# Raw-Bass fused block for four batches: LayerNorm, 16-head causal attention with RoPE and QK-norm, output projection, FP8-quantised FFN, all hand-synchronised

A Trainium2 kernel in raw Bass, reviewed for correctness before it was run.

## The reference

~~~python
import numpy as np
import jax
import jax.numpy as jnp
def _softmax(x, axis=-1):
    return jax.nn.softmax(x, axis=axis)
def _gelu(x):
    return jax.nn.gelu(x, approximate=True)
def _silu(x):
    return jax.nn.silu(x)
def _sigmoid(x):
    return jax.nn.sigmoid(x)
def _layernorm(x, axis=-1, eps=1e-05):
    m = jnp.mean(x, axis=axis, keepdims=True)
    v = jnp.var(x, axis=axis, keepdims=True)
    return (x - m) / jnp.sqrt(v + eps)
def _scatter_add(tgt, idx, src, axis=0):
    return tgt.at[idx].add(src)
def _segment_sum(src, seg, n):
    return jax.ops.segment_sum(src, seg, n)
kernel_name = 'mk_seq_preln_d1_jaxref_r4_cd75f1'
def setup_inputs(seed: int=0):
    np.random.seed(seed)
    _w = jnp.asarray
    def _L0_attn_setup():
        import jax, jax.numpy as jnp
        import numpy as np
        B, N, H = (1, 1024, 512)
        NH, HD = (16, H // 16)
        WINDOW = 1024
        EPS = 1e-06
        THETA = 10000.0
        NEG = -1e+30
        def rmsnorm(x, w):
            var = jnp.mean(jnp.square(x.astype(jnp.float32)), axis=-1, keepdims=True)
            return (x * jax.lax.rsqrt(var + EPS)).astype(w.dtype) * w
        def rotate_half(x):
            x1, x2 = (x[..., :x.shape[-1] // 2], x[..., x.shape[-1] // 2:])
            return jnp.concatenate((-x2, x1), axis=-1)
        key = jax.random.key(seed)
        k1, k2, k3 = jax.random.split(key, 3)
        x = jax.random.normal(k1, (B, N, H), dtype=jnp.float32)
        w_qkv = jax.random.normal(k2, (H, 3 * H), dtype=jnp.float32) * (1.0 / np.sqrt(H))
        w_out = jax.random.normal(k3, (H, H), dtype=jnp.float32) * (1.0 / np.sqrt(H))
        q_gamma = jnp.ones((HD,), dtype=jnp.float32)
        k_gamma = jnp.ones((HD,), dtype=jnp.float32)
        return {'x': x, 'w_qkv': w_qkv, 'w_out': w_out, 'q_gamma': q_gamma, 'k_gamma': k_gamma}
    _L0_attn_in = _L0_attn_setup()
    def _L0_ffn_setup():
        import jax, jax.numpy as jnp
        import numpy as np
        BLOCK = 128
        MAXVAL = 448.0
        def _quant_dequant(x_flat):
            xb = x_flat.reshape(-1, BLOCK)
            s = jnp.max(jnp.abs(xb), axis=1, keepdims=True) / MAXVAL
            q = (xb / s).astype(jnp.float8_e4m3fn)
            return (q.astype(jnp.float32) * s).reshape(x_flat.shape)
        key = jax.random.key(seed)
        k1, k2 = jax.random.split(key)
        B, T, D, OUT = (4, 1024, 512, 512)
        x = jax.random.normal(k1, (B, T, D), dtype=jnp.float32)
        limit = float(np.sqrt(6.0 / (D + OUT)))
        weight = jax.random.uniform(k2, (OUT, D), minval=-limit, maxval=limit, dtype=jnp.float32)
        return {'x': x, 'weight': weight}
    _L0_ffn_in = _L0_ffn_setup()
    _d = {'L0_attn_x': _L0_attn_in['x'], 'L0_attn_w_qkv': _L0_attn_in['w_qkv'], 'L0_attn_w_out': _L0_attn_in['w_out'], 'L0_attn_q_gamma': _L0_attn_in['q_gamma'], 'L0_attn_k_gamma': _L0_attn_in['k_gamma'], 'L0_ffn_weight': _L0_ffn_in['weight']}
    _x0 = _d['L0_attn_x']
    _d['L0_attn_x'] = jax.random.normal(jax.random.fold_in(jax.random.key(seed), 1), (4, 512, 512), dtype=_x0.dtype)
    del _x0
    return _d
def reference(L0_attn_x, L0_attn_w_qkv, L0_attn_w_out, L0_attn_q_gamma, L0_attn_k_gamma, L0_ffn_weight):
    def _L0_attn_ref(x, w_qkv, w_out, q_gamma, k_gamma):
        import jax, jax.numpy as jnp
        import numpy as np
        B, N, H = (1, 1024, 512)
        NH, HD = (16, H // 16)
        WINDOW = 1024
        EPS = 1e-06
        THETA = 10000.0
        NEG = -1e+30
        def rmsnorm(x, w):
            var = jnp.mean(jnp.square(x.astype(jnp.float32)), axis=-1, keepdims=True)
            return (x * jax.lax.rsqrt(var + EPS)).astype(w.dtype) * w
        def rotate_half(x):
            x1, x2 = (x[..., :x.shape[-1] // 2], x[..., x.shape[-1] // 2:])
            return jnp.concatenate((-x2, x1), axis=-1)
        b, n, _ = x.shape
        qkv = jnp.einsum('bnh,hm->bnm', x, w_qkv)
        q, k, v = jnp.split(qkv, 3, axis=-1)
        q = q.reshape(b, n, NH, HD).transpose(0, 2, 1, 3)
        k = k.reshape(b, n, NH, HD).transpose(0, 2, 1, 3)
        v = v.reshape(b, n, NH, HD).transpose(0, 2, 1, 3)
        q = rmsnorm(q, q_gamma)
        k = rmsnorm(k, k_gamma)
        inv_freq = 1.0 / THETA ** (jnp.arange(0, HD, 2, dtype=jnp.float32) / HD)
        t = jnp.arange(n, dtype=jnp.float32)
        freqs = t[:, None] * inv_freq[None, :]
        emb = jnp.concatenate((freqs, freqs), axis=-1)
        cos = jnp.cos(emb)[None, None, :, :]
        sin = jnp.sin(emb)[None, None, :, :]
        q = q * cos + rotate_half(q) * sin
        k = k * cos + rotate_half(k) * sin
        kv_len = k.shape[-2]
        q_idx = jnp.arange(n)[:, None] + (kv_len - n)
        k_idx = jnp.arange(kv_len)[None, :]
        mask = (q_idx >= k_idx) & (q_idx - k_idx <= WINDOW)
        scores = jnp.einsum('bhqd,bhkd->bhqk', q, k) / np.sqrt(HD)
        scores = jnp.where(mask[None, None, :, :], scores, NEG)
        attn = jax.nn.softmax(scores, axis=-1)
        out = jnp.einsum('bhqk,bhkd->bhqd', attn, v)
        out = out.transpose(0, 2, 1, 3).reshape(b, n, H)
        return jnp.einsum('bnh,hm->bnm', out, w_out)
    def _L0_ffn_ref(x, weight):
        import jax, jax.numpy as jnp
        import numpy as np
        BLOCK = 128
        MAXVAL = 448.0
        def _quant_dequant(x_flat):
            xb = x_flat.reshape(-1, BLOCK)
            s = jnp.max(jnp.abs(xb), axis=1, keepdims=True) / MAXVAL
            q = (xb / s).astype(jnp.float8_e4m3fn)
            return (q.astype(jnp.float32) * s).reshape(x_flat.shape)
        B, T, D = x.shape
        x_deq = _quant_dequant(x.reshape(-1)).reshape(B * T, D)
        w_deq = _quant_dequant(weight.reshape(-1)).reshape(weight.shape)
        out = x_deq @ w_deq.T
        return out.reshape(B, T, -1)
    x = L0_attn_x
    x = x + _L0_attn_ref(_layernorm(x, axis=-1), L0_attn_w_qkv, L0_attn_w_out, L0_attn_q_gamma, L0_attn_k_gamma)
    x = x + _L0_ffn_ref(_layernorm(x, axis=-1), L0_ffn_weight)
    return x
_drawn_inputs = setup_inputs
def setup_inputs(seed=0):
    import zlib
    import numpy as np
    out = dict(_drawn_inputs(seed))
    spreads = {'L0_attn_q_gamma': (1.0, 0.2), 'L0_attn_k_gamma': (1.0, 0.551)}
    factors = {}
    for name, (base, spread) in spreads.items():
        noise = np.random.default_rng([zlib.crc32(name.encode()), seed]).standard_normal(out[name].shape)
        drawn = base * np.exp(spread * noise) if base else spread * noise
        out[name] = jnp.asarray(drawn.astype(out[name].dtype))
    for name, factor in factors.items():
        out[name] = (out[name] * factor).astype(out[name].dtype)
    return out
~~~

## The kernel

A first version; none has passed the check yet.

The kernel runs the whole pre-norm block on one core in hand-written engine streams, with head group `s+1` projected and rotated while group `s` is in softmax, and the previous batch's output projection and FFN filling the gaps. Float32 accuracy comes from float32r hi/lo splits, stacked along the contraction for the scores. A first score pass gives the row maxima; a second, transposed pass folds in the negated maximum as an extra contraction row, so the exponentials feed the value matmul directly. FP8 rounding is done arithmetically with exponent masks, and a runtime loop covers the middle batches.

~~~python
from contextlib import ExitStack
import numpy as np
import concourse.bass as bass
from concourse import mybir
ALU = mybir.AluOpType
ACT = mybir.ActivationFunctionType
AX = mybir.AxisListType
F32 = mybir.dt.float32
F32R = mybir.dt.float32r
BF16 = mybir.dt.bfloat16
I32 = mybir.dt.int32
P = 128
B, N, D = 4, 512, 512
HD = 32
HALF = HD // 2
HG = P // HD
G = D // P
TT = N // P
QKV_G = 3 * P
SPLIT_ROWS = 3 * HD
SHIFT_ROW = SPLIT_ROWS
LN_EPS = 1e-5
RMS_EPS = 1e-6
THETA = 10000.0
NEG = -1e30
FP8_MAX = 448.0
FP8_MIN_NORMAL = 2.0 ** -6
ROUND_4BIT = 1.5 * 2.0 ** 20
EXPONENT_BITS = 0x7F800000
SM_SCALE = 1.0 / float(np.sqrt(HD))
S_UNITS = ([(0, (0, 1, 2, 3))] + [(1, (0, 1)), (1, (2, 3))]
           + [(2, (j,)) for j in range(HG)] + [(3, (j,)) for j in range(HG)])
NS = len(S_UNITS)
ST_UNITS = ([[(j, 0, 0)] for j in range(HG)]
            + [[(j, 1, 0), (j, 3, N - P)] for j in range(HG)]
            + [[(j, 2, 0), (j + 1, 2, N // 2)] for j in (0, 2)])
NST = len(ST_UNITS)
STACKS = 6 * HG
SLOTS = {0: [], 1: [0], 2: [1], 3: [2, 3]}
QUANTS = {0: [0], 1: [1], 2: [2, 3], 3: []}
QC = 8
def rope_tables():
    inv = (np.float32(1.0) / np.power(np.float32(THETA), np.arange(0, HD, 2, dtype=np.float32) / np.float32(HD),
                                      dtype=np.float32)).astype(np.float32)
    freqs = (np.arange(N, dtype=np.float32)[:, None] * inv[None, :]).astype(np.float32)
    cos, sin = np.cos(freqs.astype(np.float64)), np.sin(freqs.astype(np.float64))
    both = np.stack([np.concatenate([cos, cos], 1), np.concatenate([-sin, sin], 1)], 0).astype(np.float32)
    return np.ascontiguousarray(both.reshape(2, TT, P, HD).transpose(2, 0, 1, 3))
def build_program(nc, x, w_qkv, w_out, q_gamma, k_gamma, w_ffn, rope, out):
    with ExitStack() as ctx:
        def sb(name, shape, dt=F32):
            return ctx.enter_context(nc.sbuf_tensor(name, shape, dt))
        def ps(name, shape, dt=F32):
            return ctx.enter_context(nc.psum_tensor(name, shape, dt))
        def sem(name):
            return ctx.enter_context(nc.semaphore(name))
        wqkv_hi = sb("wqkv_hi", [P, G, 3 * D], F32R)
        wqkv_lo = sb("wqkv_lo", [P, G, 3 * D], F32R)
        wout_hi = sb("wout_hi", [P, G, D], F32R)
        wout_lo = sb("wout_lo", [P, G, D], F32R)
        wffn_hi = sb("wffn_hi", [P, G, D], F32R)
        wffn_lo = sb("wffn_lo", [P, G, D], F32R)
        ident = sb("ident", [P, P])
        ident_bf = sb("ident_bf", [P, P], BF16)
        mask_q = sb("mask_q", [P, P], BF16)
        mask_k = sb("mask_k", [P, P], BF16)
        ones = sb("ones", [P, HD])
        wait_v = sb("wait_v", [P, 1])
        wait_p = sb("wait_p", [P, 1])
        half_neg = sb("half_neg", [P, 2 * HG * TT])
        table = sb("table", [P, 2, TT, HD])
        gamma = sb("gamma", [P, 2, HD])
        rope_c = sb("rope_c", [P, 2, TT, HD])
        rope_s = sb("rope_s", [P, 2, TT, HD])
        xh = sb("xh", [P, TT, D])
        ln_st = sb("ln_st", [P, TT, 6])
        ln_mv = sb("ln_mv", [P, TT, 2])
        ln_var = sb("ln_var", [P, TT])
        ln_rs = sb("ln_rs", [P, TT])
        hT_hi = sb("hT_hi", [P, TT, G, P], F32R)
        hT_lo = sb("hT_lo", [P, TT, G, P], F32R)
        qkv = sb("qkv", [P, 2, TT, QKV_G])
        rot = sb("rot", [P, TT, 2 * P])
        tmp = sb("tmp", [P, TT, 2 * P])
        ss = sb("ss", [P, 2 * HG * TT])
        ssv = sb("ssv", [P, 2 * HG * TT])
        rs = sb("rs", [P, 2 * HG * TT])
        qkT_hi = sb("qkT_hi", [P, 2, N], F32R)
        qkT_lo = sb("qkT_lo", [P, 2, N], F32R)
        q_stack = sb("q_stack", [P, HG, N], F32R)
        k_stack = sb("k_stack", [P, HG, N], F32R)
        rowmax = sb("rowmax", [P, 2, HG * TT])
        negmax = sb("negmax", [HG * TT, P], F32R)
        prob = sb("prob", [P, NST, N])
        den_t = sb("den_t", [P, N])
        den_r = sb("den_r", [P, N // HD])
        att = sb("att", [P, N])
        attT_hi = sb("attT_hi", [P, G, N], F32R)
        attT_lo = sb("attT_lo", [P, G, N], F32R)
        x1 = sb("x1", [P, TT, D])
        f_st = sb("f_st", [P, 6])
        f_mv = sb("f_mv", [P, 2])
        f_var = sb("f_var", [P, 1])
        f_rs = sb("f_rs", [P, 1])
        amax = sb("amax", [P, G])
        scl = sb("scl", [P, 2, G])
        rscl = sb("rscl", [P, G])
        y = sb("y", [P, D])
        mag = sb("mag", [P, D])
        q8 = sb("q8", [P, 2, D], BF16)
        q8T = sb("q8T", [P, G, P], F32R)
        acc = sb("acc", [P, 2, D])
        gp = [ps(f"gp{i}", [P, 512]) for i in range(2)]
        sp_ = [ps(f"sp{i}", [P, 512]) for i in range(2)]
        tp = [ps(f"tp{i}", [P, 512]) for i in range(2)]
        pv = ps("pv", [P, 512])
        dn = ps("dn", [P, 512])
        s_wload = [sem(f"w_loaded{i}") for i in range(G)]
        s_tload = sem("tables_loaded")
        s_const = sem("constants_ready")
        s_pool_c = sem("constants_step")
        s_const_v = sem("vector_constants_ready")
        s_fold = sem("tables_folded")
        s_whi = sem("wqkv_hi_ready")
        s_wlo = sem("wqkv_lo_ready")
        s_wout_ld = sem("wout_loaded")
        s_wout_hi = sem("wout_hi_ready")
        s_wout_lo = sem("wout_lo_ready")
        s_wffn_ld = sem("wffn_loaded")
        s_wq = sem("wffn_quant_step")
        s_wq_T = sem("wffn_transposed")
        s_wffn_hi = sem("wffn_hi_ready")
        s_wffn_lo = sem("wffn_lo_ready")
        s_x = sem("x_loaded")
        s_st = sem("ln_stats")
        s_mv = sem("ln_moments")
        s_var = sem("ln_var_eps")
        s_rs = sem("ln_rstd")
        s_h = sem("h_ready")
        s_hT = sem("h_transposed")
        s_hT_hi = sem("hT_hi_ready")
        s_hT_lo = sem("hT_lo_ready")
        s_qkv = sem("qkv_done")
        s_raw = sem("qkv_copied")
        s_sq = sem("squares_ready")
        s_ss = sem("square_sums")
        s_ssv = sem("mean_squares")
        s_rrs = sem("head_rstd")
        s_cos = sem("cos_part")
        s_sin = sem("sin_part")
        s_rsum = sem("rotated")
        s_rope = sem("qk_ready")
        s_qkT = sem("qk_transposed")
        s_qk_hi = sem("qkT_hi_ready")
        s_qk_lo = sem("qkT_lo_ready")
        s_stack = sem("stack_loaded")
        s_S = sem("scores_done")
        s_max = sem("rowmax_ready")
        s_mT = sem("rowmax_transposed")
        s_mneg = sem("negmax_ready")
        s_m = sem("shift_loaded")
        s_T = sem("t_scores_done")
        s_exp = sem("exp_done")
        s_pv = sem("pv_done")
        s_dt = sem("den_transposed")
        s_dr = sem("den_reciprocal")
        s_db = sem("den_broadcast")
        s_att = sem("att_ready")
        s_att_hi = sem("attT_hi_ready")
        s_att_lo = sem("attT_lo_ready")
        s_x1l = sem("residual_loaded")
        s_op = sem("out_proj_done")
        s_x1 = sem("x1_ready")
        s_fst = sem("ffn_ln_step")
        s_frs = sem("ffn_rstd")
        s_q = sem("quant_step")
        s_qT = sem("q8_transposed")
        s_qTc = sem("q8T_ready")
        s_ff = sem("ffn_done")
        s_acc = sem("acc_step")
        s_out = sem("out_stored")
        wq_stage = [prob[:, 3 * i:3 * i + 3, :].rearrange("p a n -> p (a n)") for i in range(3)]
        wq_stage.append(x1[:, 0:3, :].rearrange("p a n -> p (a n)"))
        def f(ap):
            return ap.bitcast(F32)
        def batches(eng, body):
            body(0, True, False)
            with eng.Fori(1, B - 1) as b:
                body(b, False, False)
            body(B - 1, False, True)
        block = ctx.enter_context(nc.Block())
        @block.sync
        def _(q):
            x_t = x.rearrange("b (t p) d -> b p t d", p=P)
            out_t = out.rearrange("b (t p) d -> b t p d", p=P)
            def load_x(b):
                q.dma_start(xh[:], x_t[bass.ds(b, 1)].rearrange("o p t d -> p (o t) d")).then_inc(s_x, 16)
            def stack(s):
                if not (isinstance(s, int) and s == 0):
                    q.wait_ge(s_T, NST * s)
                for i, (dst, part) in enumerate(((q_stack, (qkT_hi, qkT_hi, qkT_lo)),
                                                 (k_stack, (qkT_hi, qkT_lo, qkT_hi)))):
                    q.wait_ge(s_qk_lo, 2 * s + i + 1)
                    for r in range(3):
                        for j in range(HG):
                            q.dma_start(f(dst[r * HD:(r + 1) * HD, j, :]),
                                        f(part[r][j * HD:(j + 1) * HD, i, :])).then_inc(s_stack, 16)
            def store(p, tiles):
                for t in tiles:
                    q.wait_ge(s_acc, G * (4 * p + t + 1))
                    q.dma_start(out_t[bass.ds(p, 1), t].rearrange("o p d -> p (o d)"),
                                acc[:, t % 2, :]).then_inc(s_out, 16)
            q.dma_start(xh[:], x_t[0]).then_inc(s_x, 16)
            for i in range(G):
                q.dma_start(wq_stage[i], w_qkv[i * P:(i + 1) * P, :]).then_inc(s_wload[i], 16)
            q.dma_start(table[:], rope).then_inc(s_tload, 16)
            q.dma_start(gamma[:, 0, :], q_gamma.rearrange("(o n) -> o n", o=1).to_broadcast([P, HD])).then_inc(s_tload, 16)
            q.dma_start(gamma[:, 1, :], k_gamma.rearrange("(o n) -> o n", o=1).to_broadcast([P, HD])).then_inc(s_tload, 16)
            stack(0)
            q.wait_ge(s_wlo, G)
            q.dma_start(x1[:], w_out.rearrange("(g p) n -> p g n", p=P)).then_inc(s_wout_ld, 16)
            def body(b, first, last):
                for hg in range(G):
                    s = 4 * b + hg
                    if hg == 0 and not last:
                        q.wait_ge(s_hT, TT * (b + 1))
                        load_x(b + 1)
                    q.wait_ge(s_mneg, s + 1)
                    q.dma_start(f(q_stack[SHIFT_ROW:SHIFT_ROW + 1, :, :]),
                                f(negmax[:])).then_inc(s_m, 16)
                    if first and hg == 0:
                        q.wait_ge(s_wout_lo, 1)
                        q.dma_start(x1[:], w_ffn.rearrange("(t p) n -> p t n", p=P)).then_inc(s_wffn_ld, 16)
                    if not first:
                        store(b - 1, SLOTS[hg])
                    if hg == 3:
                        if first:
                            q.wait_ge(s_wq_T, G)
                        else:
                            q.wait_ge(s_acc, G * TT * b)
                        q.dma_start(x1[:], x_t[bass.ds(b, 1)].rearrange("o p t d -> p (o t) d")).then_inc(s_x1l, 16)
                    if not (last and hg == 3):
                        stack(s + 1)
            batches(q, body)
            store(B - 1, range(TT))
            q.wait_ge(s_out, 16 * (2 + B * TT))
        @block.tensor
        def _(pe):
            def split_product(dst, a_hi, a_lo, w_hi, w_lo, n):
                for i in range(n):
                    pe.matmul(dst, a_hi(i), w_hi(i), start=(i == 0), stop=False)
                    pe.matmul(dst, a_hi(i), w_lo(i), start=False, stop=False)
                    mm = pe.matmul(dst, a_lo(i), w_hi(i), start=False, stop=(i == n - 1))
                return mm
            def banks_free(s):
                pe.wait_ge(s_mneg, s + 1)
                pe.wait_ge(s_raw, min(TT * (s + 2), TT * G * B) if isinstance(s, int) else TT * (s + 2))
            def transpose_h(b, t):
                pe.wait_ge(s_h, TT * b + t + 1)
                if t >= 2:
                    pe.wait_ge(s_hT_lo, TT * b + t - 1)
                for g in range(G):
                    mm = pe.transpose(gp[t % 2][:, g * P:(g + 1) * P], xh[:, t, g * P:(g + 1) * P], ident[:])
                mm.then_inc(s_hT, 1)
            def project(s, b, hg, t):
                pe.wait_ge(s_hT_lo, TT * b + t + 1)
                if t >= 2:
                    pe.wait_ge(s_raw, TT * s + t - 1)
                else:
                    if isinstance(s, int) and s == 0:
                        pe.wait_ge(s_hT_lo, TT - 1 + t)
                    else:
                        pe.wait_ge(s_qk_lo, 2 * (s - 1) + 1 + t)
                def w(part):
                    def cols(i):
                        return part[:, i, :].rearrange("p (c n) -> p c n", c=3)[:, :, hg * P:(hg + 1) * P]
                    return cols
                split_product(gp[t % 2][:, 0:QKV_G], lambda i: hT_hi[:, t, i, :], lambda i: hT_lo[:, t, i, :],
                              w(wqkv_hi), w(wqkv_lo), G).then_inc(s_qkv, 1)
            def transpose_qk(s):
                pe.wait_ge(s_rope, s + 1)
                for i in range(2):
                    for t in range(TT):
                        mm = pe.transpose(gp[i][:, t * P:(t + 1) * P], rot[:, t, i * P:(i + 1) * P], ident[:])
                    mm.then_inc(s_qkT, 1)
            def scores(s, hg, u):
                t, heads = S_UNITS[u]
                if u == 0:
                    pe.wait_ge(s_stack, 16 * STACKS * (s + 1))
                if not (isinstance(s, int) and s == 0 and u < 2):
                    pe.wait_ge(s_max, NS * s + u - 1)
                bank = sp_[(NS * hg + u) % 2]
                width = (t + 1) * P
                for i, j in enumerate(heads):
                    lo = i * width
                    pe.matmul(bank[:, lo + t * P:lo + width], ident_bf[:], mask_q[:], start=True, stop=False,
                              skip_group_check=True)
                    mm = pe.matmul(bank[:, lo:lo + width], q_stack[0:SPLIT_ROWS, j, t * P:(t + 1) * P],
                                   k_stack[0:SPLIT_ROWS, j, 0:width], start=False, stop=True,
                                   skip_group_check=True)
                mm.then_inc(s_S, 1)
            def transpose_max(s, hg, after_qkv):
                pe.wait_ge(s_max, NS * (s + 1))
                if after_qkv:
                    pe.wait_ge(s_raw, TT * (s + 1) + 3)
                else:
                    pe.wait_ge(s_qk_lo, 2 * s + 2)
                pe.transpose(gp[0][0:HG * TT, 0:P], rowmax[:, hg % 2, :], ident[:]).then_inc(s_mT, 1)
            def t_scores(s, v):
                if v == 0:
                    pe.wait_ge(s_m, 16 * (s + 1))
                if not (isinstance(s, int) and s == 0 and v < 2):
                    pe.wait_ge(s_exp, NST * s + v - 1)
                bank = tp[v % 2]
                for j, kt, lo in ST_UNITS[v]:
                    width = N - kt * P
                    pe.matmul(bank[:, lo:lo + P], ident_bf[:], mask_k[:], start=True, stop=False,
                              skip_group_check=True)
                    mm = pe.matmul(bank[:, lo:lo + width], k_stack[0:SHIFT_ROW + 1, j, kt * P:(kt + 1) * P],
                                   q_stack[0:SHIFT_ROW + 1, j, kt * P:N], start=False, stop=True,
                                   skip_group_check=True)
                mm.then_inc(s_T, 1)
            def attend(s, hg, units, need, first_chunk, last_chunk):
                pe.wait_ge(s_exp, NST * s + need)
                if first_chunk and not (isinstance(s, int) and s == 0):
                    pe.wait_ge(s_att, s)
                by_kt = {}
                for v in units:
                    for j, kt, lo in ST_UNITS[v]:
                        by_kt.setdefault(kt, []).append((v, j, lo))
                for dst, val in ((pv, True), (dn, False)):
                    for n, (kt, parts) in enumerate(by_kt.items()):
                        for v, j, lo in parts:
                            c = slice(j * HD, (j + 1) * HD)
                            lhs = qkv[:, hg % 2, kt, 2 * P + j * HD:2 * P + (j + 1) * HD] if val else ones[:]
                            mm = pe.matmul(dst[c, kt * P:N], lhs, prob[:, v, lo:lo + N - kt * P],
                                           start=(kt == 0), stop=(last_chunk and n == len(by_kt) - 1),
                                           skip_group_check=True)
                mm.then_inc(s_pv, 1)
            def out_proj(p, t, s):
                if t == 0:
                    pe.wait_ge(s_att_lo, G * (p + 1))
                    pe.wait_ge(s_wout_lo, 1)
                    banks_free(s)
                if t >= 2:
                    pe.wait_ge(s_x1, TT * p + t - 1)
                cols = slice(t * P, (t + 1) * P)
                split_product(gp[t % 2][:], lambda i: attT_hi[:, i, cols], lambda i: attT_lo[:, i, cols],
                              lambda i: wout_hi[:, i, :], lambda i: wout_lo[:, i, :], G).then_inc(s_op, 1)
            def ffn(p, t, s, first_in_slot):
                n = TT * p + t
                pe.wait_ge(s_q, QC * (n + 1))
                if first_in_slot:
                    banks_free(s)
                else:
                    pe.wait_ge(s_acc, G * n)
                for g in range(G):
                    mm = pe.transpose(gp[0][:].bitcast(BF16)[:, g * P:(g + 1) * P], q8[:, t % 2, g * P:(g + 1) * P], ident_bf[:])
                mm.then_inc(s_qT, 1)
                pe.wait_ge(s_qTc, n + 1)
                for g in range(G):
                    if g == 0 and t == 0:
                        pe.wait_ge(s_wffn_lo, G)
                    if g >= 2:
                        pe.wait_ge(s_acc, G * n + g - 1)
                    bank = gp[(g + 1) % 2]
                    pe.matmul(bank[:], q8T[:, g, :], wffn_hi[:, g, :], start=True, stop=False)
                    pe.matmul(bank[:], q8T[:, g, :], wffn_lo[:, g, :], start=False, stop=True).then_inc(s_ff, 1)
            def transpose_wffn(t):
                pe.wait_ge(s_wq, (QC + 1) * (t + 1))
                if t == 0:
                    banks_free(1)
                if t >= 2:
                    pe.wait_ge(s_wffn_lo, t - 1)
                for g in range(G):
                    mm = pe.transpose(gp[t % 2][:, g * P:(g + 1) * P], x1[:, t, g * P:(g + 1) * P], ident[:])
                mm.then_inc(s_wq_T, 1)
            def body(b, first, last):
                for hg in range(G):
                    s = 4 * b + hg
                    more = not (last and hg == 3)
                    nb, nhg = (b, hg + 1) if hg < 3 else (b + 1, 0)
                    u = 0
                    for t in range(TT):
                        if more:
                            project(s + 1, nb, nhg, t)
                        for _ in range(3 if t < 3 else NS - 9):
                            scores(s, hg, u)
                            u += 1
                    transpose_max(s, hg, more)
                    if hg == 0 and not first:
                        for t in range(TT):
                            out_proj(b - 1, t, s)
                    if not first:
                        for i, t in enumerate(SLOTS[hg]):
                            ffn(b - 1, t, s, i == 0)
                    if first and hg == 1:
                        for t in range(TT):
                            transpose_wffn(t)
                    if hg == 2 and not last:
                        banks_free(s)
                        if not first:
                            pe.wait_ge(s_acc, G * (TT * (b - 1) + 2))
                        for t in range(TT):
                            transpose_h(b + 1, t)
                    for v in range(6):
                        t_scores(s, v)
                    attend(s, hg, range(0, 4), 4, True, False)
                    for v in range(6, 8):
                        t_scores(s, v)
                    if more:
                        banks_free(s)
                        if not first:
                            if hg == 0:
                                pe.wait_ge(s_x1, TT * b)
                            else:
                                pe.wait_ge(s_acc, G * (TT * (b - 1) + SLOTS[hg][-1] + 1))
                        elif hg == 1:
                            pe.wait_ge(s_wffn_lo, G)
                        if hg == 2 and not last:
                            pe.wait_ge(s_hT_lo, TT * (b + 2))
                        transpose_qk(s + 1)
                    for v in range(8, 10):
                        t_scores(s, v)
                    attend(s, hg, range(4, 8), 8, False, False)
                    attend(s, hg, range(8, 10), 10, False, True)
            pe.wait_ge(s_const, 1)
            for t in range(TT):
                transpose_h(0, t)
            pe.wait_ge(s_wlo, G)
            for t in range(TT):
                project(0, 0, 0, t)
            pe.wait_ge(s_raw, TT)
            transpose_qk(0)
            pe.wait_ge(s_const_v, 1)
            batches(pe, body)
            last = G * B - 1
            for t in range(TT):
                out_proj(B - 1, t, last)
            for t in range(TT):
                if t == 0:
                    pe.wait_ge(s_x1, TT * B)
                ffn(B - 1, t, last, t == 0)
        @block.scalar
        def _(act):
            def h_hi(b, t):
                act.wait_ge(s_hT, TT * b + t + 1)
                if t == 0 and not (isinstance(b, int) and b == 0):
                    act.wait_ge(s_qkv, TT * G * b)
                act.copy(hT_hi[:, t, :, :].rearrange("p g n -> p (g n)"), gp[t % 2][:]).then_inc(s_hT_hi, 1)
            def copy_qkv(s, nhg):
                for t in range(TT):
                    act.wait_ge(s_qkv, TT * s + t + 1)
                    if t == 0 and not (isinstance(s, int) and s < 2):
                        act.wait_ge(s_pv, 3 * (s - 1))
                    act.copy(qkv[:, nhg % 2, t, :], gp[t % 2][:, 0:QKV_G]).then_inc(s_raw, 1)
                act.wait_ge(s_raw, TT * (s + 1))
                if not (isinstance(s, int) and s == 0):
                    act.wait_ge(s_rsum, s)
                act.activation(tmp[:], qkv[:, nhg % 2, :, 0:2 * P], ACT.Square).then_inc(s_sq, 1)
            def qk_hi(s):
                for i in range(2):
                    act.wait_ge(s_qkT, 2 * s + i + 1)
                    if i == 0 and not (isinstance(s, int) and s == 0):
                        act.wait_ge(s_stack, 16 * STACKS * s)
                    act.copy(qkT_hi[:, i, :], gp[i][:]).then_inc(s_qk_hi, 1)
            def exps(s, units):
                for v in units:
                    act.wait_ge(s_T, NST * s + v + 1)
                    if not (isinstance(s, int) and s == 0) and v in (0, 4, 8):
                        act.wait_ge(s_pv, 3 * (s - 1) + v // 4 + 1)
                    act.activation(prob[:, v, :], tp[v % 2][:], ACT.Exp, scale=SM_SCALE).then_inc(s_exp, 1)
            def q8_copy(n):
                act.wait_ge(s_qT, 2 + n + 1)
                if not (isinstance(n, int) and n == 0):
                    act.wait_ge(s_ff, G * n)
                act.copy(q8T[:].rearrange("p g n -> p (g n)"), gp[0][:].bitcast(BF16)[:, 0:D]).then_inc(s_qTc, 1)
            def body(b, first, last):
                for hg in range(G):
                    s = 4 * b + hg
                    more = not (last and hg == 3)
                    if more:
                        copy_qkv(s + 1, (hg + 1) % G)
                    act.wait_ge(s_mT, s + 1)
                    if not (first and hg == 0):
                        act.wait_ge(s_m, 16 * s)
                    act.mul(negmax[:], gp[0][0:HG * TT, 0:P], -1.0).then_inc(s_mneg, 1)
                    if first and hg == 0:
                        act.wait_ge(s_wout_ld, 16)
                        act.copy(wout_hi[:], x1[:]).then_inc(s_wout_hi, 1)
                    if first and hg == 1:
                        for t in range(TT):
                            act.wait_ge(s_wq_T, t + 1)
                            act.copy(wffn_hi[:, :, t * P:(t + 1) * P],
                                     gp[t % 2][:].rearrange("p (g n) -> p g n", g=G)).then_inc(s_wffn_hi, 1)
                    if not first:
                        for t in SLOTS[hg]:
                            q8_copy(TT * (b - 1) + t)
                    if hg == 2 and not last:
                        for t in range(TT):
                            h_hi(b + 1, t)
                    exps(s, range(8))
                    if more:
                        qk_hi(s + 1)
                    exps(s, range(8, 10))
            for t in range(TT):
                h_hi(0, t)
            for i in range(G):
                act.wait_ge(s_wload[i], 16)
                act.copy(wqkv_hi[:, i, :], wq_stage[i]).then_inc(s_whi, 1)
            copy_qkv(0, 0)
            qk_hi(0)
            act.wait_ge(s_wlo, G)
            batches(act, body)
            for t in range(TT):
                q8_copy(TT * (B - 1) + t)
        @block.vector
        def _(dve):
            def ln_stats(b):
                dve.wait_ge(s_x, 16 * (b + 1))
                for t in range(TT):
                    dve.bn_stats(ln_st[:, t, :], xh[:, t, :]).then_inc(s_st, 1)
                dve.wait_ge(s_st, TT * (b + 1))
                dve.tensor_copy(wait_v[:], ones[:, 0:1])
                for t in range(TT):
                    dve.bn_aggr(ln_mv[:, t, :], ln_st[:, t, :]).then_inc(s_mv, 1)
                dve.wait_ge(s_mv, TT * (b + 1))
                dve.tensor_scalar(ln_var[:], ln_mv[:, :, 1], LN_EPS, None, ALU.add).then_inc(s_var, 1)
            def ln_apply(b):
                dve.wait_ge(s_rs, b + 1)
                for t in range(TT):
                    dve.tensor_scalar(xh[:, t, :], xh[:, t, :], ln_mv[:, t, 0:1], ln_rs[:, t:t + 1],
                                      ALU.subtract, ALU.mult).then_inc(s_h, 1)
            def h_lo(b):
                for t in range(TT):
                    dve.wait_ge(s_hT_hi, TT * b + t + 1)
                    dve.tensor_tensor(hT_lo[:, t, :, :].rearrange("p g n -> p (g n)"), gp[t % 2][:],
                                      f(hT_hi[:, t, :, :]).rearrange("p g n -> p (g n)"),
                                      ALU.subtract).then_inc(s_hT_lo, 1)
            def rotate(s, nhg):
                raw = qkv[:, nhg % 2, :, 0:2 * P].rearrange("p t (i j n) -> p t i j n", i=2, j=HG)
                t4 = tmp[:].rearrange("p t (i j n) -> p t i j n", i=2, j=HG)
                dve.wait_ge(s_sq, s + 1)
                dve.tensor_reduce(ss[:], tmp[:].rearrange("p t (h n) -> p (t h) n", n=HD), AX.X, ALU.add).then_inc(s_ss, 1)
                dve.wait_ge(s_ss, s + 1)
                dve.tensor_scalar(ssv[:], ss[:], 1.0 / HD, RMS_EPS, ALU.mult, ALU.add).then_inc(s_ssv, 1)
                for i in range(2):
                    for h in range(2):
                        src = raw[:, :, i, :, (1 - h) * HALF:(2 - h) * HALF]
                        sin = rope_s[:, i, :, h * HALF:(h + 1) * HALF].unsqueeze(2).to_broadcast([P, TT, HG, HALF])
                        dve.tensor_tensor(t4[:, :, i, :, h * HALF:(h + 1) * HALF], src, sin, ALU.mult).then_inc(s_sin, 1)
                dve.wait_ge(s_sin, 4 * (s + 1))
                dve.wait_ge(s_cos, 2 * (s + 1))
                dve.tensor_tensor(rot[:], rot[:], tmp[:], ALU.add).then_inc(s_rsum, 1)
                dve.wait_ge(s_rsum, s + 1)
                dve.wait_ge(s_rrs, s + 1)
                r = rot[:].rearrange("p t (h n) -> p (t h) n", n=HD)
                dve.tensor_tensor(r, r, rs[:].unsqueeze(2).to_broadcast([P, 2 * HG * TT, HD]), ALU.mult).then_inc(s_rope, 1)
            def qk_lo(s):
                for i in range(2):
                    dve.wait_ge(s_qk_hi, 2 * s + i + 1)
                    dve.tensor_tensor(qkT_lo[:, i, :], gp[i][:], f(qkT_hi[:, i, :]), ALU.subtract).then_inc(s_qk_lo, 1)
            def row_max(s, hg):
                if not (isinstance(s, int) and s < 2):
                    dve.wait_ge(s_mT, s - 1)
                m = rowmax[:, hg % 2, :].rearrange("p (j t) -> p j t", t=TT)
                for u, (t, heads) in enumerate(S_UNITS):
                    dve.wait_ge(s_S, NS * s + u + 1)
                    w = (t + 1) * P
                    src = sp_[(NS * hg + u) % 2][:, 0:w * len(heads)].rearrange("p (j n) -> p j n", n=w)
                    dve.tensor_reduce(m[:, heads[0]:heads[-1] + 1, t], src, AX.X, ALU.max).then_inc(s_max, 1)
            def normalise(s):
                dve.wait_ge(s_pv, 3 * (s + 1))
                dve.transpose(den_t[:], dn[:]).then_inc(s_dt, 1)
                dve.wait_ge(s_dt, s + 1)
                dve.reciprocal(den_r[:], den_t[:].rearrange("p (c n) -> p c n", n=HD)[:, :, 0]).then_inc(s_dr, 1)
                dve.wait_ge(s_dr, s + 1)
                dve.transpose(den_t[:], den_r[:].unsqueeze(2).to_broadcast([P, N // HD, HD])).then_inc(s_db, 1)
                dve.wait_ge(s_db, s + 1)
                if not (isinstance(s, int) and s == 0):
                    dve.wait_ge(s_att_lo, s)
                dve.tensor_tensor(att[:], pv[:], den_t[:], ALU.mult).then_inc(s_att, 1)
            def quantise(src, scale, out_q, done, at, free):
                k = [0]
                def link(ins):
                    k[0] += 1
                    ins.then_inc(done, 1)
                    dve.wait_ge(done, at + k[0])
                blk = src.rearrange("p (g n) -> p g n", g=G)
                link(dve.tensor_reduce(amax[:], blk, AX.X, ALU.max, apply_absolute_value=True))
                link(dve.tensor_scalar(scale, amax[:], 1.0 / FP8_MAX, None, ALU.mult))
                link(dve.reciprocal(rscl[:], scale))
                link(dve.tensor_tensor(y[:].rearrange("p (g n) -> p g n", g=G), blk,
                                       rscl[:].unsqueeze(2).to_broadcast([P, G, P]), ALU.mult))
                link(dve.tensor_scalar(mag[:].bitcast(I32), y[:].bitcast(I32), EXPONENT_BITS, None, ALU.bitwise_and))
                link(dve.tensor_scalar(mag[:], mag[:], FP8_MIN_NORMAL, ROUND_4BIT, ALU.max, ALU.mult))
                k[0] += 1
                dve.tensor_tensor(y[:], y[:], mag[:], ALU.add).then_inc(done, 1)
                dve.wait_ge(done, at + k[0])
                if free is not None:
                    free()
                dve.tensor_tensor(out_q, y[:], mag[:], ALU.subtract).then_inc(done, 1)
            def ffn_quant(p, t):
                n = TT * p + t
                src = x1[:, t, :]
                if t == 0:
                    dve.wait_ge(s_x1, TT * (p + 1))
                dve.bn_stats(f_st[:], src).then_inc(s_fst, 1)
                dve.wait_ge(s_fst, 4 * n + 1)
                dve.tensor_copy(wait_v[:], ones[:, 0:1])
                dve.bn_aggr(f_mv[:], f_st[:]).then_inc(s_fst, 1)
                dve.wait_ge(s_fst, 4 * n + 2)
                dve.tensor_scalar(f_var[:], f_mv[:, 1:2], LN_EPS, None, ALU.add).then_inc(s_fst, 1)
                dve.wait_ge(s_frs, n + 1)
                dve.tensor_scalar(y[:], src, f_mv[:, 0:1], f_rs[:], ALU.subtract, ALU.mult).then_inc(s_fst, 1)
                dve.wait_ge(s_fst, 4 * n + 4)
                def free():
                    dve.wait_ge(s_qT, n + 1)
                quantise(y[:], scl[:, t % 2, :], q8[:, t % 2, :], s_q, QC * n, free)
            def ffn_sum(p, t):
                n = TT * p + t
                dve.wait_ge(s_out, 16 * (n + 1))
                for g in range(G):
                    dve.wait_ge(s_ff, G * n + g + 1)
                    if g:
                        dve.wait_ge(s_acc, G * n + g)
                    a = acc[:, t % 2, :]
                    dve.scalar_tensor_tensor(out=a, in0=gp[(g + 1) % 2][:], scalar=scl[:, t % 2, g:g + 1],
                                             in1=x1[:, t, :] if g == 0 else a,
                                             op0=ALU.mult, op1=ALU.add).then_inc(s_acc, 1)
            def out_sum(p):
                dve.wait_ge(s_x1l, 16 * (p + 1))
                for t in range(TT):
                    dve.wait_ge(s_op, TT * p + t + 1)
                    dve.tensor_tensor(x1[:, t, :], gp[t % 2][:], x1[:, t, :], ALU.add).then_inc(s_x1, 1)
            def wffn_quant():
                dve.wait_ge(s_wffn_ld, 16)
                for t in range(TT):
                    src = x1[:, t, :]
                    quantise(src, scl[:, 0, :], y[:], s_wq, (QC + 1) * t, None)
                    dve.wait_ge(s_wq, (QC + 1) * t + QC)
                    dve.tensor_tensor(src.rearrange("p (g n) -> p g n", g=G), y[:].rearrange("p (g n) -> p g n", g=G),
                                      scl[:, 0, :].unsqueeze(2).to_broadcast([P, G, P]), ALU.mult).then_inc(s_wq, 1)
                    dve.wait_ge(s_wq, (QC + 1) * (t + 1))
            def wffn_split():
                for t in range(TT):
                    dve.wait_ge(s_wffn_hi, t + 1)
                    cols = slice(t * P, (t + 1) * P)
                    dve.tensor_tensor(wffn_lo[:, :, cols], gp[t % 2][:].rearrange("p (g n) -> p g n", g=G),
                                      f(wffn_hi[:, :, cols]), ALU.subtract).then_inc(s_wffn_lo, 1)
            def body(b, first, last):
                for hg in range(G):
                    s = 4 * b + hg
                    more = not (last and hg == 3)
                    row_max(s, hg)
                    if more:
                        rotate(s + 1, (hg + 1) % G)
                    if first and hg == 0:
                        dve.wait_ge(s_wout_hi, 1)
                        dve.tensor_tensor(wout_lo[:], x1[:], f(wout_hi[:]), ALU.subtract).then_inc(s_wout_lo, 1)
                    if first and hg == 1:
                        wffn_quant()
                        wffn_split()
                    if not first:
                        if hg == 0:
                            out_sum(b - 1)
                        for t in SLOTS[hg]:
                            ffn_sum(b - 1, t)
                    if hg == 1 and not last:
                        ln_stats(b + 1)
                    if not first:
                        for t in QUANTS[hg][:1]:
                            ffn_quant(b - 1, t)
                    if hg == 1 and not last:
                        ln_apply(b + 1)
                    if hg == 2 and not last:
                        h_lo(b + 1)
                    if not first:
                        for t in QUANTS[hg][1:]:
                            ffn_quant(b - 1, t)
                    if more:
                        qk_lo(s + 1)
                    normalise(s)
            dve.memset(ones[:], 1.0).then_inc(s_const_v, 1)
            dve.wait_ge(s_const_v, 1)
            for i in range(2):
                dve.memset(q8[:, i, 0:2], 0.0).then_inc(s_qT, 1)
                dve.memset(acc[:, i, 0:1], 0.0).then_inc(s_out, 16)
            ln_stats(0)
            ln_apply(0)
            h_lo(0)
            for i in range(G):
                dve.wait_ge(s_whi, i + 1)
                dve.tensor_tensor(wqkv_lo[:, i, :], wq_stage[i], f(wqkv_hi[:, i, :]), ALU.subtract).then_inc(s_wlo, 1)
            dve.wait_ge(s_tload, 48)
            for i in range(2):
                dve.tensor_tensor(rope_c[:, i], table[:, 0], gamma[:, i, :].unsqueeze(1).to_broadcast([P, TT, HD]),
                                  ALU.mult).then_inc(s_fold, 1)
                for h in range(2):
                    dve.tensor_tensor(rope_s[:, i, :, h * HALF:(h + 1) * HALF], table[:, 1, :, h * HALF:(h + 1) * HALF],
                                      gamma[:, i, (1 - h) * HALF:(2 - h) * HALF].unsqueeze(1).to_broadcast([P, TT, HALF]),
                                      ALU.mult).then_inc(s_fold, 1)
            dve.wait_ge(s_fold, 6)
            rotate(0, 0)
            qk_lo(0)
            batches(dve, body)
            p = B - 1
            out_sum(p)
            ffn_quant(p, 0)
            for t in range(TT):
                if t + 1 < TT:
                    ffn_quant(p, t + 1)
                ffn_sum(p, t)
        @block.gpsimd
        def _(pool):
            def power(dst, src, done):
                pool.tensor_tensor(dst, src, half_neg[:, 0:src.shape[-1]], ALU.pow).then_inc(done, 1)
            def rotate(s, nhg):
                raw = qkv[:, nhg % 2, :, 0:2 * P].rearrange("p t (i j n) -> p t i j n", i=2, j=HG)
                r = rot[:].rearrange("p t (i j n) -> p t i j n", i=2, j=HG)
                pool.wait_ge(s_raw, TT * (s + 1))
                if not (isinstance(s, int) and s == 0):
                    pool.wait_ge(s_qkT, 2 * s)
                for i in range(2):
                    cos = rope_c[:, i, :, :].unsqueeze(2).to_broadcast([P, TT, HG, HD])
                    pool.tensor_tensor(r[:, :, i], raw[:, :, i], cos, ALU.mult).then_inc(s_cos, 1)
                pool.wait_ge(s_ssv, s + 1)
                if not (isinstance(s, int) and s == 0):
                    pool.wait_ge(s_rope, s)
                power(rs[:], ssv[:], s_rrs)
            def split_att(s, hg, b):
                pool.wait_ge(s_att, s + 1)
                if hg == 0 and not (isinstance(b, int) and b == 0):
                    pool.wait_ge(s_op, TT * b)
                pool.tensor_tensor(wait_p[:], half_neg[:, 0:1], half_neg[:, 0:1], ALU.add)
                pool.tensor_copy(attT_hi[:, hg, :], att[:]).then_inc(s_att_hi, 1)
                pool.wait_ge(s_att_hi, s + 1)
                pool.tensor_tensor(attT_lo[:, hg, :], att[:], f(attT_hi[:, hg, :]), ALU.subtract).then_inc(s_att_lo, 1)
            def ln_power(b):
                pool.wait_ge(s_var, b + 1)
                power(ln_rs[:], ln_var[:], s_rs)
            def ffn_power(p, t):
                n = TT * p + t
                pool.wait_ge(s_fst, 4 * n + 3)
                power(f_rs[:], f_var[:], s_frs)
            def body(b, first, last):
                for hg in range(G):
                    s = 4 * b + hg
                    if not (last and hg == 3):
                        rotate(s + 1, (hg + 1) % G)
                    if hg == 1 and not last:
                        ln_power(b + 1)
                    if not first:
                        for t in QUANTS[hg]:
                            ffn_power(b - 1, t)
                    split_att(s, hg, b)
            def step(ins, count=[0]):
                count[0] += 1
                ins.then_inc(s_pool_c, 1)
                pool.wait_ge(s_pool_c, count[0])
            step(pool.memset(half_neg[:], -0.5))
            ln_power(0)
            step(pool.memset(ident[:], 0.0))
            step(pool.affine_select(ident[:], ident[:], pattern=[[-1, P]], compare_op=ALU.not_equal, fill=1.0,
                                    base=0, channel_multiplier=1))
            step(pool.tensor_copy(ident_bf[:], ident[:]))
            step(pool.memset(mask_q[:], 0.0))
            step(pool.affine_select(mask_q[:], mask_q[:], pattern=[[-1, P]], compare_op=ALU.is_ge, fill=NEG,
                                    base=0, channel_multiplier=1))
            step(pool.memset(mask_k[:], 0.0))
            step(pool.memset(f(k_stack[SHIFT_ROW:SHIFT_ROW + HD, :, :]), 1.0))
            pool.affine_select(mask_k[:], mask_k[:], pattern=[[1, P]], compare_op=ALU.is_ge, fill=NEG,
                               base=0, channel_multiplier=-1).then_inc(s_const, 1)
            pool.wait_ge(s_fold, 6)
            rotate(0, 0)
            batches(pool, body)
            for t in range(TT):
                ffn_power(B - 1, t)
_NAMES = ["L0_attn_x", "L0_attn_w_qkv", "L0_attn_w_out", "L0_attn_q_gamma", "L0_attn_k_gamma", "L0_ffn_weight"]
def kernel(**inputs):
    import numpy as _np
    import concourse.bacc as _bacc
    from concourse import mybir as _mybir
    from concourse.bass_utils import run_bass_kernel_spmd as _run
    nc = _bacc.Bacc("TRN2", target_bir_lowering=False, num_devices=1, dynamic_dma_scratch_size=2048)
    arrays = {f"in_{n}": _np.ascontiguousarray(inputs[n]) for n in _NAMES}
    arrays["in_rope"] = rope_tables()
    args = [nc.dram_tensor(n, a.shape, _mybir.dt.from_np(a.dtype), kind="ExternalInput").ap() for n, a in arrays.items()]
    args.append(nc.dram_tensor("out_0", (B, N, D), _mybir.dt.float32, kind="ExternalOutput").ap())
    build_program(nc, *args)
    r = _run(nc, [arrays], core_ids=[0])
    return r.results[0]["out_0"]
~~~

## The check

The check is the build for the chip, then a run in the instruction-level simulator with its race detector on. The run must end, and the outputs must be finite and agree with the reference within bounds. The ways it can end:

A. it passes
B. a data race: two accesses to the same memory (SBUF, PSUM or DRAM) that nothing orders, a PSUM bank conflict among them
C. a semaphore race: a wait that different increments can meet, or an increment or clear that is not ordered with a wait and can change what the wait sees
D. deadlock or hang: instructions wait on each other for ever, whether the build finds the cycle, the simulator stops, or the run times out
E. NaN or inf turns up in an output or on the way
F. wrong values: finite, but they differ from the reference by more than the check allows
G. a read of memory that was never written or still holds another tile's data, or an access out of bounds
H. the build refuses the kernel: no space, an operand or instruction that the hardware rules do not allow, or a check of the builder such as low-precision accumulation
I. the chip stops the program with an error

## The review, before the run

**Space.** The SBUF tensors sum to about 219,200 bytes per partition. That fits 224 KiB less the 2 KiB scratch requested. Eight PSUM tensors take exactly eight banks.

**gp banks (most reused).**
- `project` at t<2 waits `s_qk_lo >= 2(s-1)+1+t`, so `transpose_qk` of the previous group has been read.
- `transpose_max` waits `TT*(s+1)+3`, which is the t=2 copy out of `gp[0]`.
- `banks_free` adds `s_mneg` and the fourth copy. `out_proj`, `ffn`, `transpose_wffn` and `transpose_h` all start behind it.
- `transpose_qk` then waits on the slot's last reader: `s_x1`, `s_acc`, `s_wffn_lo` or `s_hT_lo`.
- The tail `out_proj` is ordered after the last `ffn_sum` through `s_att_lo` and DVE program order.

Safe.

**Other banks.** `sp_` parity follows 11·s+u and `tp` follows 10·s+v. Each write waits for the reader two units back. `pv` and `dn` wait `s_att >= s`. Safe.

**Written bits.** The mask matmul clears the bank and sets its 128 columns; the score matmul adds there and overwrites elsewhere. Later `start=True` writes touch only finished neighbours. In `attend`, each head opens its own quadrant. The Trainium skill's PSUM page makes the zero region bank × quadrant, so heads do not disturb each other.

**SBUF reuse.**
- `stack(s+1)` waits `s_T >= 10(s+1)`, and this also protects the shift row.
- `negmax` waits `s_m >= 16s`.
- `qkv` waits `s_pv >= 3(s-1)`.
- `prob` is released in three chunks.
- `xh` waits `s_hT`.
- `x1` passes from `w_qkv` staging to `w_out`, `w_ffn` and the residual behind `s_wlo`, `s_wout_lo`, `s_wq_T` and `s_acc`.

Same-engine read-after-write pairs carry waits. Safe.

**DMA counts.** `s_x`, `s_m` and `s_x1l` have one transfer outstanding. `s_stack` (24 × 16 per group) and `s_tload` (48) are waited only at full totals. The four weight loads have separate semaphores.

**`s_out` is different, and is the least trusted place.** DVE seeds it with `dve.memset(acc[:, i, 0:1], 0.0).then_inc(s_out, 16)` twice, and every store adds 16. `ffn_sum` waits `dve.wait_ge(s_out, 16 * (n + 1))` before overwriting `acc[:, t % 2, :]`.

At n=2 the threshold is 48, meaning two seeds plus store 0. Store 1 is issued once `s_acc >= 8`, and `ffn_sum(1)` needed only the two seeds (32). Nothing therefore makes store 0 finish before store 1 starts. Seeds plus store 1 also make 48, as does a mixture of partial completions. The wait would then pass while store 0 may still be reading `acc[:, 0, :]`.

The pattern repeats: at `ffn_sum(n+1)`, stores n-1 and n can both be in flight. Both go through the sync queue, but the Trainium skill's DMA page says completion is not FIFO per issuing engine and asks for one semaphore per in-flight slot. It also wants a DMA semaphore dedicated and zero at first use; this one is 32. One semaphore per `acc` slot would close it. A detector that treats one queue as ordered would let it through.

**`s_qT`** is also seeded by DVE, but PE's first increment follows `s_q`, so its counts are ordered.

**Deadlock.** Per-slot orders agree on all engines, including the hg=2 chain of `ffn_sum`, `ffn_quant(2)`, `h_lo`, `ffn_quant(3)`, and the tail. No cycle found.

**Layouts and numerics.**
- Row 96 receives (j,t,p) order, matching `negmax`.
- RoPE signs and the gamma halves match the reference.
- Two 32×32 transposes spread the reciprocal correctly.
- `1.5*2^20` times the exponent rounds to three mantissa bits, with subnormal spacing 2^-9.
- Every PSUM column read has been written.

**Build doubts.** The shift DMA pairs `[1,4,512]` with `[16,128]`. DVE transposes a broadcast 3-D view. float32r operands are filled through float32 bitcasts. DVE increments a semaphore by 16. Pool uses `pow`.

Chances: A 28%, B 6%, C 42%, D 3%, E 1%, F 4%, G 1%, H 14%, I 1%.

Forecast: C.

## The result

The version failed with a semaphore race.

~~~text
SemaphoreRace: DVE (I-6065) waits for semaphore $166 out_stored >= 240, which can be met by SP (I-537) (incremented it to 240) and also by SP (I-539) (incremented it to 256): on hardware the wait may pass after either.
~~~

## The repair

A later version passed the same check. Against the failing version:

~~~diff
--- before.py
+++ after.py
@@ -178,7 +178,7 @@
         s_qTc = sem("q8T_ready")
         s_ff = sem("ffn_done")
         s_acc = sem("acc_step")
-        s_out = sem("out_stored")
+        s_out = [sem(f"out_stored{i}") for i in range(2)]
         wq_stage = [prob[:, 3 * i:3 * i + 3, :].rearrange("p a n -> p (a n)") for i in range(3)]
         wq_stage.append(x1[:, 0:3, :].rearrange("p a n -> p (a n)"))
         def f(ap):
@@ -209,7 +209,7 @@
                 for t in tiles:
                     q.wait_ge(s_acc, G * (4 * p + t + 1))
                     q.dma_start(out_t[bass.ds(p, 1), t].rearrange("o p d -> p (o d)"),
-                                acc[:, t % 2, :]).then_inc(s_out, 16)
+                                acc[:, t % 2, :]).then_inc(s_out[t % 2], 16)
             q.dma_start(xh[:], x_t[0]).then_inc(s_x, 16)
             for i in range(G):
                 q.dma_start(wq_stage[i], w_qkv[i * P:(i + 1) * P, :]).then_inc(s_wload[i], 16)
@@ -243,7 +243,8 @@
                         stack(s + 1)
             batches(q, body)
             store(B - 1, range(TT))
-            q.wait_ge(s_out, 16 * (2 + B * TT))
+            for i in range(2):
+                q.wait_ge(s_out[i], 16 * (1 + B * TT // 2))
         @block.tensor
         def _(pe):
             def split_product(dst, a_hi, a_lo, w_hi, w_lo, n):
@@ -619,7 +620,7 @@
                 quantise(y[:], scl[:, t % 2, :], q8[:, t % 2, :], s_q, QC * n, free)
             def ffn_sum(p, t):
                 n = TT * p + t
-                dve.wait_ge(s_out, 16 * (n + 1))
+                dve.wait_ge(s_out[t % 2], 16 * (1 + TT // 2 * p + t // 2))
                 for g in range(G):
                     dve.wait_ge(s_ff, G * n + g + 1)
                     if g:
@@ -685,7 +686,7 @@
             dve.wait_ge(s_const_v, 1)
             for i in range(2):
                 dve.memset(q8[:, i, 0:2], 0.0).then_inc(s_qT, 1)
-                dve.memset(acc[:, i, 0:1], 0.0).then_inc(s_out, 16)
+                dve.memset(acc[:, i, 0:1], 0.0).then_inc(s_out[i], 16)
             ln_stats(0)
             ln_apply(0)
             h_lo(0)
~~~

## Why

**The fault.** One semaphore, `s_out`, counts the stores from both halves of the double-buffered `acc`. Every store, from either half, adds to it through `acc[:, t % 2, :]).then_inc(s_out, 16)`. The reuse guard in `ffn_sum` is `dve.wait_ge(s_out, 16 * (n + 1))`, which is a total over both halves.

**The arithmetic of the message.**
- The two seed memsets, `dve.memset(acc[:, i, 0:1], 0.0).then_inc(s_out, 16)`, bring the count to 32. Store number k, counted from zero, then brings it to 32 + 16(k+1).
- A wait for 240 means n + 1 = 15, so n = 14, p = 3 and t = 2. This is the third `ffn_sum` of the tail loop after `batches(dve, body)`. It is about to overwrite `acc[:, 0, :]`.
- The value 240 is reached by store 12 (p = 3, t = 0), and 256 by store 13 (p = 3, t = 1). Both are issued by `store(B - 1, range(TT))`. By these values they are I-537 and I-539.

**Why both can be in flight.** Store 13 waits only for `s_acc` at 4 × 14 = 56, that is, for `ffn_sum` of n = 13 to finish. That `ffn_sum` waited for 224, which store 11 supplies. SP has no wait on `s_out` before its final one. So no line requires store 12 to finish before store 13 is issued.

When DVE waits for 240, the count can be made up from store 11's level plus increments of store 12, or some from each store. The wait is meant to say that store 12 has finished reading half 0, and the count does not say that.

**The repair.** `s_out = [sem(f"out_stored{i}") for i in range(2)]` gives each half its own semaphore, and `then_inc(s_out[t % 2], 16)` and the seed line follow it. The wait becomes `dve.wait_ge(s_out[t % 2], 16 * (1 + TT // 2 * p + t // 2))`.

For n = 14 that is 16 × (1 + 6 + 1) = 128 on half 0. The seed and the seven stores 0, 2, 4, …, 12 make exactly 128. The next store on half 0, number 14, needs `s_acc` at 60, which comes only after this `ffn_sum`. So nothing else can supply the count.

The same holds in general. At the wait for any tile, all earlier stores of its half are needed, and the next one cannot have been issued. The final waits of 16 × (1 + 8) = 144 on each half cover one seed and eight stores.

This cures the fault: each wait's count can now be met only by the seed and the earlier stores of its own half. Every line of the diff belongs to the change. The seeding by DVE stays, and the repaired version passed, so seeding was not what the check objected to.

**What is not settled.** The same lines run for earlier tiles, with no `s_out` wait between the stores either. There, though, SP issues other transfers between most of the stores; only the two of `SLOTS[3]` are issued one right after the other. After store 0, for example, come the transfers of `stack(6)`, and all of them must complete, through the scores of group 6, before `s_mneg` lets SP reach store 1. A completion increment lands after every earlier write of its DMA engine, so those transfers may order store 0 before store 1; nothing of the kind stands between stores 12 and 13. The message names only the wait at n = 14. Whether the detector judged the earlier waits ordered by this path, or judged them by simulated timing, is not shown.

## On a chip

It could do harm. The Trainium skill's page "DMA: Bandwidth & Descriptors" says that a DMA's engines finish independently and that a later DMA's completions can fill an earlier one's count, so DVE could overwrite `acc[:, 0, :]` while store 12 still reads it, and output rows would silently hold another tile's values. That rests on the skill page and the code; no chip run is shown.

## The review in hindsight

The forecast was right, and the deciding step was to ask which stores can be in flight at one wait: "Nothing therefore makes store 0 finish before store 1 starts." It set the threshold of 48 against the increments that could reach it, and it proposed the remedy that the repair took, "One semaphore per `acc` slot".

Its worked example was n = 2, while the tool named n = 14. For n = 2 the review did not weigh the transfers of `stack(6)`, which SP issues after store 0 and which must complete before store 1, so its "Nothing therefore" is not established there; it does hold for stores 12 and 13. The remark that the pattern repeats at `ffn_sum(n+1)` covers that instance, but the tail was not worked out. There `store(B - 1, range(TT))` issues its stores with only `s_acc` waits between them.

Two side remarks carried little. The complaint that the semaphore holds 32 at its first DMA use was no part of this failure, since the repaired version keeps a seed on each semaphore and passed. "A detector that treats one queue as ordered would let it through" was a fair hedge, but this detector did not accept stores 12 and 13 as ordered, though the same engine issued both.

## What to carry to other kernels

When a double-buffered tile is drained by DMA, list the transfers that can be in flight at each reuse wait, and ask whether increments of any other transfer can reach the threshold. If the halves share one semaphore, a running total does not by itself tell which half is free. Give each half its own semaphore, recount seed, per-tile threshold and final total, and confirm that the next transfer on that half cannot start before the wait has passed. Work out the tail of the loop as well as its body.
